# A change to a kernel

A Trainium2 kernel in Tile for eight cores. Each change is traced through the code before it is run; then its result is given, and at the end why.

## The inputs

From the reference program:

~~~python
kernel_name = 'mk_flamingo_gated_d1_seqx_r4_28e059'
~~~

The reference program's inputs, by name, type and shape, before any split over the cores:

~~~text
x: bfloat16 [16, 256, 512]
ctx_2048: bfloat16 [16, 256, 512]
g_xattn: bfloat16 [1]
g_ffn: bfloat16 [1]
L0_xattn_time_decay: bfloat16 [512]
L0_xattn_time_first: bfloat16 [512]
L0_ffn_router: bfloat16 [512, 8]
L0_ffn_w_up_gate: bfloat16 [8, 512, 704]
L0_ffn_w_down: bfloat16 [8, 352, 512]
L0_ffn_shared_w_up_gate: bfloat16 [512, 2816]
L0_ffn_shared_w_down: bfloat16 [1408, 512]
~~~

## The kernel

This version passes the check below.

~~~python
from concourse import bass, mybir
from concourse.masks import make_identity
from concourse.libnrt import TRN2_NUM_CORES_PER_NODE, PhysicalAddress, get_dma_mask_from_physical, logical_to_physical_core_id
AF = mybir.ActivationFunctionType
ALU = mybir.AluOpType
AX = mybir.AxisListType
F32 = mybir.dt.float32
BF = mybir.dt.bfloat16
U32 = mybir.dt.uint32
I32 = mybir.dt.int32
P = 128
D = 512
T = 256
E = 8
I = 352
J = 1408
CAP = 1280.0
SHIFT = 20.0
W = 130
NT = 15
NS = 12
NODE = TRN2_NUM_CORES_PER_NODE
def routes(node_id_4):
    phys = [logical_to_physical_core_id(lg, node_id_4, trn_type="TRN2") for lg in range(NODE)]
    return {phys[lg]: (lg % 8, phys[lg - lg % 8]) for lg in range(NODE)}
def input_shard_spec():
    c = ("core_a", "core_b", "hbm")
    return {"x": (c, None, None), "ctx_2048": (c, None, None)}
def kernel(tc, ins, outs):
    nc = tc.nc
    out = outs[0]
    pid = nc.partition_id()
    groups = [list(range(8))]
    with (
        tc.sbuf_pool(name="const", bufs=1) as cp,
        tc.sbuf_pool(name="wts", bufs=1) as wp,
        tc.sbuf_pool(name="wk", bufs=1) as sp,
        tc.sbuf_pool(name="wk2", bufs=2) as sp2,
        tc.sbuf_pool(name="wk4", bufs=3) as sp4,
        tc.psum_pool(name="ps", bufs=2) as pp,
    ):
        ep_cm = tc.sbuf_pool(name='early', bufs=1)
        ep = ep_cm.__enter__()
        x_sb = ep.tile([P, 4, D], BF, name="x_sb")
        v_sb = ep.tile([P, 4, D], BF, name="v_sb")
        td = cp.tile([P, 4], BF, name="td")
        tf = cp.tile([P, 4], BF, name="tf")
        gg = cp.tile([P, 2], BF, name="gg")
        rt = cp.tile([P, 4, E], BF, name="rt")
        for h in range(2):
            nc.sync.dma_start(out=x_sb[:, h, :], in_=ins["x"][0, h * P:(h + 1) * P, :])
        nc.sync.dma_start(out=td[:], in_=ins["L0_xattn_time_decay"][:].rearrange("(c p) -> p c", p=P))
        nc.sync.dma_start(out=tf[:], in_=ins["L0_xattn_time_first"][:].rearrange("(c p) -> p c", p=P))
        nc.sync.dma_start(out=x_sb[:, 2:4, :], in_=ins["x"][1].rearrange("(h p) d -> p h d", p=P))
        for b in range(2):
            nc.sync.dma_start(out=v_sb[:, 2 * b:2 * b + 2, :], in_=ins["ctx_2048"][b].rearrange("(h p) d -> p h d", p=P))
        nc.sync.dma_start(out=gg[:, 0:1], in_=ins["g_xattn"][:].unsqueeze(0).broadcast_to([P, 1]))
        nc.sync.dma_start(out=gg[:, 1:2], in_=ins["g_ffn"][:].unsqueeze(0).broadcast_to([P, 1]))
        nc.sync.dma_start(out=rt[:], in_=ins["L0_ffn_router"].rearrange("(c p) e -> p c e", p=P))
        wsu = wp.tile([P, 4, 2 * J], BF, name="wsu")
        for c in range(4):
            nc.sync.dma_start(out=wsu[:, c, :], in_=ins["L0_ffn_shared_w_up_gate"][c * P:(c + 1) * P, :])
        wsd = wp.tile([P, 11, D], BF, name="wsd")
        WU = 4 * 2 * I
        weu = wp.tile([P, E * WU], BF, name="weu")
        wed = wp.tile([P, E * 3 * D], BF, name="wed")
        xnd = nc.dram_tensor("xnd", [4 * P, D], BF)
        obuf = nc.dram_tensor("obuf", [NT * P, D], BF)
        loads = []
        for e in range(E):
            w3 = e * 3 * D
            for dst, src in ((weu[:, e * WU:(e + 1) * WU].rearrange("p (c m) -> p c m", c=4),
                              ins["L0_ffn_w_up_gate"][e].rearrange("(c p) m -> p c m", p=P)),
                             (wed[:, w3:w3 + 2 * D].rearrange("p (c d) -> p c d", c=2),
                              ins["L0_ffn_w_down"][e, 0:256, :].rearrange("(c p) d -> p c d", p=P)),
                             (wed[0:96, w3 + 2 * D:w3 + 3 * D], ins["L0_ffn_w_down"][e, 256:352, :])):
                loads.append(nc.sync.dma_start(out=dst, in_=src).ins)
        loads.append(nc.sync.dma_start(out=wsd[:], in_=ins["L0_ffn_shared_w_down"].rearrange("(c p) d -> p c d", p=P)).ins)
        nc.scalar.preload_act_table_set("natural_log_exp_and_others")
        nosync = mybir.DependencyInfo(mybir.DependencyClass.NoSync, mybir.DependencyReason.DATA)
        tp_cm = tc.sbuf_pool(name='tmp', bufs=2)
        tp = tp_cm.__enter__()
        zz = cp.tile([P, D], BF, name="zz")
        nc.vector.memset(zz[:], 0.0)
        idf = cp.tile([P, P], F32, name="idf")
        make_identity(nc, idf[:])
        idb = cp.tile([P, P], BF, name="idb")
        make_identity(nc, idb[:])
        epst = cp.tile([P, 1], F32, name="epst")
        nc.gpsimd.memset(epst[:], 1e-5)
        mh = cp.tile([P, 4], F32, name="mh")
        nc.gpsimd.memset(mh[:], -0.5)
        EEs = [tp.tile([P, 2, 2, 4, W], BF, name="EE") for b in range(2)]
        for EE in EEs:
            nc.gpsimd.memset(EE[:, :, :, :, 0:1], 0.0)
        ew = cp.tile([P, 4], F32, name="ew")
        nc.scalar.activation(ew[:], td[:], AF.Exp)
        nc.scalar.activation(ew[:], ew[:], AF.Exp, scale=-1.0)
        uab = cp.tile([P, 2, 4], F32, name="uab")
        nc.gpsimd.tensor_scalar(uab[:, 0, :], tf[:], -1.0, 0.0, op0=ALU.mult, op1=ALU.min)
        nc.gpsimd.tensor_scalar(uab[:, 1, :], tf[:], 0.0, None, op0=ALU.min)
        AB = cp.tile([P, 2, 4], F32, name="AB")
        ab_exp = nc.scalar.activation(AB[:], uab[:], AF.Exp)
        EW = ep.tile([P, 2, 4, W], F32, name="EW")
        for h in range(2):
            nc.gpsimd.tensor_copy(EW[:, h], ew[:].unsqueeze(2).broadcast_to([P, 4, W]))
            nc.gpsimd.memset(EW[:, h, :, 0:3 - h], 0.0)
        dg = ep.tile([P, 2, 4, P], BF, name="dg")
        for c in range(4):
            for j in range(2):
                nc.gpsimd.tensor_scalar(dg[:, j, c, :], idb[:], AB[:, j, c:c + 1], None, op0=ALU.mult)
        ltri = cp.tile([P, 8, 8], F32, name="ltri")
        nc.gpsimd.memset(ltri[:], 1.0)
        nc.gpsimd.affine_select(out=ltri[:], in_=ltri[:], pattern=[[1, 8], [-1, 8]], compare_op=ALU.is_gt,
                                fill=0.0, base=0, channel_multiplier=0)
        tri = cp.tile([P, P], BF, name="tri")
        nc.gpsimd.memset(tri[:], 1.0)
        nc.gpsimd.affine_select(out=tri[:], in_=tri[:], pattern=[[1, P]], compare_op=ALU.is_gt,
                                fill=0.0, base=0, channel_multiplier=-1)
        ones = cp.tile([P, P], BF, name="ones")
        nc.gpsimd.memset(ones[:], 1.0)
        iota8 = cp.tile([P, 8], F32, name="iota8")
        nc.gpsimd.iota(iota8[:], pattern=[[1, 8]], base=0, channel_multiplier=0, allow_small_or_imprecise_dtypes=True)
        iota16 = cp.tile([P, 16], F32, name="iota16")
        nc.gpsimd.iota(iota16[:], pattern=[[1, 16]], base=0, channel_multiplier=0, allow_small_or_imprecise_dtypes=True)
        iotap = cp.tile([P, 1], F32, name="iotap")
        nc.gpsimd.iota(iotap[:], pattern=[[0, 1]], base=0, channel_multiplier=1, allow_small_or_imprecise_dtypes=True)
        thr = cp.tile([P, 8, 4], F32, name="thr")
        nc.gpsimd.iota(thr[:], pattern=[[0, 8], [128, 4]], base=0, channel_multiplier=0, allow_small_or_imprecise_dtypes=True)
        ttc = cp.tile([P, 4, 2, 16], F32, name="ttc")
        nc.gpsimd.iota(ttc[:], pattern=[[1, 4], [0, 2], [0, 16]], base=0, channel_multiplier=0, allow_small_or_imprecise_dtypes=True)
        io1 = cp.tile([P, P], F32, name="io1")
        nc.gpsimd.iota(io1[:], pattern=[[1, P]], base=0, channel_multiplier=0, allow_small_or_imprecise_dtypes=True)
        iota128 = cp.tile([P, P], BF, name="iota128")
        nc.gpsimd.tensor_copy(iota128[:], io1[:])
        NX = 4
        Xb = [cp.tile([P, D], BF, name="Xb%d" % i) for i in range(NX)]
        for X in Xb:
            nc.gpsimd.memset(X[:], 0.0)
        x2 = sp.tile([P, 4, D], F32, name="x2")
        xnr = sp.tile([P, 4, D], BF, name="xnr")
        xnT = sp.tile([P, 4, 512], BF, name="xnT")
        lg = sp.tile([P, 4, E], F32, name="lg")
        hT = sp.tile([P, 11, 512], BF, name="hT")
        tg = cp.tile([P, 2], F32, name="tg")
        sync = mybir.DependencyInfo(mybir.DependencyClass.Sync, mybir.DependencyReason.DATA)
        def load_after(i, inst):
            tc.add_manual_dep(loads[i], inst.name, sync, reason="weights needed later")
        chain, pchain, achain = [], [], []
        def ordered(ch):
            def add(bi):
                if ch:
                    tc.add_manual_dep(bi.ins, ch[-1].name, nosync, reason="order of the WKV steps")
                ch.append(bi.ins)
                return bi
            return add
        dve, pool, act = ordered(chain), ordered(pchain), ordered(achain)
        achain.append(ab_exp.ins)
        last_exp = []
        warm = pp.tile([P, D], F32, name="warm", tag="pd")
        def keep_warm(n, after=None):
            for i in range(n):
                m = nc.tensor.matmul(warm[:], lhsT=zz[:, 0:P], rhs=zz[:], start=True, stop=True)
                if after is not None:
                    tc.add_manual_dep(m.ins, after.name, nosync, reason="between the WKV steps")
        mvs, rss, ks, vTs, vts, kTs, kms = [], [], [], [], [], {}, []
        for b in range(2):
            mvs.append(cp.tile([P, 2, 2], F32, name="mva%d" % b))
            rss.append(cp.tile([P, 2], F32, name="rsa%d" % b))
            ks.append(ks[0] if b else ep.tile([P, 2, D], F32, name="k_sb"))
            kms.append(cp.tile([P, 4], F32, name="km%d" % b))
            vTs.append(tp.tile([P, 4, T], BF, name="vs"))
        def ln_bn(b, h):
            st = sp2.tile([P, 6], F32, name="sta")
            dve(nc.vector.bn_stats(st[:], x_sb[:, 2 * b + h, :]))
            nc.vector.bn_aggr(mvs[b][:, h, :], st[:])
        def ln_rs(b):
            act(nc.scalar.activation(rss[b][:], mvs[b][:, :, 1], AF.Ln, bias=epst[:]))
            act(nc.scalar.activation(rss[b][:], rss[b][:], AF.Exp, scale=-0.5))
        def ln_k(b, h):
            dve(nc.vector.tensor_scalar(ks[b][:, h, :], x_sb[:, 2 * b + h, :], mvs[b][:, h, 0:1], rss[b][:, h:h + 1],
                                        op0=ALU.subtract, op1=ALU.mult))
        def ln_k_act(b, h):
            nm = sp2.tile([P, 1], F32, name="nma")
            dve(nc.vector.scalar_tensor_tensor(nm[:], mvs[b][:, h, 0:1], -1.0, rss[b][:, h:h + 1], op0=ALU.mult, op1=ALU.mult))
            act(nc.scalar.activation(ks[b][:, h, :], x_sb[:, 2 * b + h, :], AF.Identity, bias=nm[:], scale=rss[b][:, h:h + 1]))
        def v_t(b):
            vT = pp.tile([P, 4, T], BF, name="vT", tag="pa")
            for c in range(4):
                for h in range(2):
                    t = nc.tensor.transpose(vT[:, c, h * P:(h + 1) * P], v_sb[:, 2 * b + h, c * P:(c + 1) * P], idb[:])
            vts.append(vT)
            return t.ins
        def v_copy(b):
            act(nc.scalar.copy(vTs[b][:], vts[b][:]))
        def k_t(b):
            for cc in range(2):
                kTs[b, cc] = pp.tile([P, 2, 2, P], F32, name="kT", tag="pb" if b == 0 else "pc")
            for cc in range(2):
                for h in range(2):
                    for c2 in range(2):
                        c = 2 * cc + c2
                        t = nc.tensor.transpose(kTs[b, cc][:, c2, h, :], ks[b][:, h, c * P:(c + 1) * P], idf[:])
            return t.ins
        def k_max(b, cc):
            sl = slice(2 * cc, 2 * cc + 2)
            dve(nc.vector.tensor_reduce(kms[b][:, sl], kTs[b, cc][:].rearrange("p c h t -> p c (h t)"), axis=AX.X, op=ALU.max))
            dve(nc.vector.tensor_scalar(kms[b][:, sl], kms[b][:, sl], -1.0, SHIFT, op0=ALU.mult, op1=ALU.add))
        def k_exp(b, cc):
            for c2 in range(2):
                c = 2 * cc + c2
                last_exp.append(act(nc.scalar.activation(EEs[b][:, :, 0, c, 2:W], kTs[b, cc][:, c2], AF.Exp, bias=kms[b][:, c:c + 1])).ins)
        def wkv_ev(b, h):
            (dve if (b, h) == (0, 0) else pool)((nc.vector if (b, h) == (0, 0) else nc.gpsimd).tensor_mul(EEs[b][:, h, 1, :, 2:W], EEs[b][:, h, 0, :, 2:W], vTs[b][:, :, h * P:(h + 1) * P]))
        Ss, nds, xs, rs_ = {}, {}, {}, {}
        first_nd, up_mm = {}, []
        def wkv_scan(tt, a):
            b, h = tt // 2, tt % 2
            EE = EEs[b]
            src = EE[:, 0, a, :, 2:3] if h == 0 else Ss[tt - 1][:, a, :, W - 1:W]
            dve(nc.vector.tensor_copy(EE[:, h, a, :, 1:2], src))
            if a == 0:
                Ss[tt] = tp.tile([P, 2, 4, W], BF, name="S")
            S = Ss[tt]
            dve(nc.vector.tensor_tensor_scan(S[:, a].rearrange("p c t -> p (c t)"), EW[:, h].rearrange("p c t -> p (c t)"),
                                             EE[:, h, a].rearrange("p c t -> p (c t)"), 0.0, op0=ALU.mult, op1=ALU.add))
            ps = nds[tt, a] = pp.tile([P, D], F32, name="nd%d" % a, tag="pb")
            for c in range(4):
                m = nc.tensor.matmul(ps[:, c * P:(c + 1) * P], lhsT=S[:, a, c, 1:W - 1], rhs=dg[:, 0, c, :], start=True, stop=False)
                if c == 0:
                    first_nd[tt, a] = m.ins
                t = nc.tensor.matmul(ps[:, c * P:(c + 1) * P], lhsT=EE[:, h, a, c, 2:W], rhs=dg[:, 1, c, :], start=False, stop=True)
            if a == 0:
                r = rs_[tt] = tp.tile([P, D], F32, name="r")
                act(nc.scalar.activation(r[:], ps[:], AF.Ln))
                last_exp.append(act(nc.scalar.activation(r[:], r[:], AF.Exp, scale=-1.0)).ins)
            return t.ins
        def wkv_y(tt):
            r = rs_[tt]
            y = tp.tile([P, D], F32, name="y")
            dve(nc.vector.scalar_tensor_tensor(y[:], nds[tt, 1][:], tg[:, 0:1], r[:], op0=ALU.mult, op1=ALU.mult))
            if tt in (0, 3):
                dve(nc.vector.tensor_add(x2[:, tt, :], y[:], x_sb[:, tt, :]))
            else:
                pool(nc.gpsimd.tensor_add(x2[:, tt, :], y[:], x_sb[:, tt, :]))
        def wkv_bn(tt):
            mv = sp.tile([P, 1, 2], F32, name="mvb%d" % tt)
            st = sp2.tile([P, 6], F32, name="stb")
            dve(nc.vector.bn_stats(st[:], x2[:, tt, :]))
            dve(nc.vector.bn_aggr(mv[:, 0, :], st[:]))
            rs = sp.tile([P, 1], F32, name="rsb%d" % tt)
            dve(nc.vector.tensor_scalar_add(rs[:], mv[:, 0, 1:2], 1e-5))
            pool(nc.gpsimd.tensor_tensor(rs[:], rs[:], mh[:, 0:1], op=ALU.pow))
            xs[tt] = (mv, rs)
        def wkv_fin(tt):
            mv, rs = xs[tt]
            if tt in (0, 1, 3):
                xn = dve(nc.vector.tensor_scalar(xnr[:, tt, :], x2[:, tt, :], mv[:, 0, 0:1], rs[:], op0=ALU.subtract, op1=ALU.mult))
                if tt == 3:
                    load_after(3 * 5, xn.ins)
            else:
                nm = sp2.tile([P, 1], F32, name="nmb")
                dve(nc.vector.scalar_tensor_tensor(nm[:], mv[:, 0, 0:1], -1.0, rs[:], op0=ALU.mult, op1=ALU.mult))
                act(nc.scalar.activation(xnr[:, tt, :], x2[:, tt, :], AF.Identity, bias=nm[:], scale=rs[:]))
            nc.gpsimd.dma_start(out=xnd[tt * P:(tt + 1) * P, :], in_=xnr[:, tt, :])
            xT = pp.tile([P, 4, P], BF, name="xT", tag="pa")
            for c in range(4):
                nc.tensor.transpose(xT[:, c, :], xnr[:, tt, c * P:(c + 1) * P], idb[:])
            nc.scalar.copy(xnT[:, :, tt * P:(tt + 1) * P], xT[:])
            lp = pp.tile([P, E], F32, name="lp", tag="pa")
            for c in range(4):
                nc.tensor.matmul(lp[:], lhsT=xnT[:, c, tt * P:(tt + 1) * P], rhs=rt[:, c, :], start=(c == 0), stop=(c == 3))
            nc.vector.tensor_copy(lg[:, tt, :], lp[:])
        def shared_up(tt, groups=((0, 4), (4, 4), (8, 3))):
            for j0, n in groups:
                gp = pp.tile([P, 4, P], F32, name="gp", tag="pc")
                up = pp.tile([P, 4, P], F32, name="up", tag="pd")
                for dst, off in ((gp, 0), (up, J)):
                    for j in range(n):
                        for c in range(4):
                            m = nc.tensor.matmul(dst[:, j, :], lhsT=wsu[:, c, off + (j0 + j) * P:off + (j0 + j + 1) * P],
                                             rhs=xnT[:, c, tt * P:(tt + 1) * P], start=(c == 0), stop=(c == 3))
                            up_mm.append(m.ins)
                late = tt == 0 or (tt == 1 and j0 < 8)
                if late:
                    gc = sp.tile([P, 4, P], BF, name="gc%d_%d" % (tt, j0))
                    nc.scalar.copy(gc[:, 0:n, :], gp[:, 0:n, :])
                    gp = gc
                sg = sp2.tile([P, 4, P], BF, name="sg")
                si = nc.scalar.activation(sg[:, 0:n, :], gp[:, 0:n, :], AF.Silu)
                for le in last_exp[-1:]:
                    tc.add_manual_dep(si.ins, le.name, mybir.DependencyInfo(mybir.DependencyClass.NoSync, mybir.DependencyReason.DATA),
                                  reason="one activation table switch")
                hs = hT[:, j0:j0 + n, tt * P:(tt + 1) * P]
                if tt < 2:
                    nc.scalar.copy(hs, up[:, 0:n, :])
                    nc.gpsimd.tensor_mul(hs, sg[:, 0:n, :], hs)
                else:
                    m = nc.vector.tensor_mul(hs, sg[:, 0:n, :], up[:, 0:n, :])
                    tc.add_manual_dep(m.ins, xi_done[0].name, nosync, reason="the routed tiles wait for the slots")
        tail = ordered([])
        def shared_down(tt, dst):
            dp = pp.tile([P, D], F32, name="dp", tag="pb")
            for j in range(11):
                nc.tensor.matmul(dp[:], lhsT=hT[:, j, tt * P:(tt + 1) * P], rhs=wsd[:, j, :], start=(j == 0), stop=(j == 10))
            if dst is not None:
                tail(nc.vector.scalar_tensor_tensor(dst, dp[:], tg[:, 1:2], x2[:, tt, :], op0=ALU.mult, op1=ALU.add))
            return dp
        keep_warm(10)
        ln_bn(0, 0)
        ln_bn(0, 1)
        ln_rs(0)
        ln_k_act(0, 1)
        ln_k(0, 0)
        k_t(0)
        t = v_t(0)
        keep_warm(6, t)
        ln_bn(1, 0)
        ln_bn(1, 1)
        v_copy(0)
        ln_rs(1)
        for cc in range(2):
            k_max(0, cc)
            k_exp(0, cc)
        ln_k_act(1, 0)
        ln_k_act(1, 1)
        t = wkv_scan(0, 0)
        k_t(1)
        v_t(1)
        keep_warm(2, t)
        tq = cp.tile([P, 2], F32, name="tq")
        dve(nc.vector.tensor_scalar(tq[:], gg[:], 15.0, -15.0, op0=ALU.min, op1=ALU.max))
        act(nc.scalar.activation(tq[:], tq[:], AF.Exp, scale=2.0))
        v_copy(1)
        wkv_ev(0, 0)
        t = wkv_scan(0, 1)
        keep_warm(15, t)
        dve(nc.vector.tensor_scalar_add(tq[:], tq[:], 1.0))
        k_max(1, 0)
        k_exp(1, 0)
        dve(nc.vector.reciprocal(tq[:], tq[:]))
        dve(nc.vector.tensor_scalar(tg[:], tq[:], -2.0, 1.0, op0=ALU.mult, op1=ALU.add))
        wkv_ev(0, 1)
        wkv_y(0)
        wkv_bn(0)
        k_max(1, 1)
        k_exp(1, 1)
        wkv_fin(0)
        wkv_scan(1, 0)
        wkv_scan(1, 1)
        wkv_ev(1, 0)
        wkv_scan(2, 0)
        wkv_y(1)
        wkv_scan(2, 1)
        wkv_ev(1, 1)
        wkv_bn(1)
        wkv_scan(3, 0)
        wkv_fin(1)
        wkv_y(2)
        wkv_scan(3, 1)
        wkv_bn(2)
        wkv_y(3)
        wkv_fin(2)
        wkv_bn(3)
        wkv_fin(3)
        tp_cm.__exit__(None, None, None)
        ep_cm.__exit__(None, None, None)
        xi_done = []
        rp_cm = tc.sbuf_pool(name='rcv', bufs=1)
        rp = rp_cm.__enter__()
        m8 = sp.tile([P, 4, 8], F32, name="m8")
        i8 = sp.tile([P, 4, 8], U32, name="i8")
        TX = sp.tile([P, 4, 2, 3, 8], BF, name="TX")
        A = TX[:, :, :, 2, :]
        As = sp.tile([P, 4, 8], BF, name="As")
        C = sp.tile([P, 4, 8], F32, name="C")
        pr = sp.tile([P, 4, 2, 8], F32, name="pr")
        rk = sp.tile([P, 4, 2], F32, name="rk")
        P1 = sp.tile([P, 4, 2, P], BF, name="P1")
        cnt = sp.tile([P, 8], F32, name="cnt")
        ix = pp.tile([P, 3, 8], F32, name="ix", tag="pb")
        for t0, t1 in ((0, 2), (2, 4)):
            n = t1 - t0
            g = slice(t0, t1)
            for tt in range(t0, t1):
                nc.vector.max(m8[:, tt, :], lg[:, tt, :])
                nc.vector.max_index(i8[:, tt, :], m8[:, tt, :], lg[:, tt, :])
            nc.vector.tensor_tensor(A[:, g], iota8[:].unsqueeze(1).unsqueeze(1).broadcast_to([P, n, 2, 8]),
                                    i8[:, g, 0:2].unsqueeze(3).broadcast_to([P, n, 2, 8]), op=ALU.is_equal)
            nc.vector.tensor_add(As[:, g], A[:, g, 0, :], A[:, g, 1, :])
            cps = pp.tile([P, 3, 8], F32, name="cps", tag="pa")
            for i, tt in enumerate(range(t0, t1)):
                for t2 in range(tt):
                    nc.tensor.matmul(cps[:, i, :], lhsT=ones[:], rhs=As[:, t2, :], start=(t2 == 0), stop=False)
                nc.tensor.matmul(cps[:, i, :], lhsT=tri[:], rhs=As[:, tt, :], start=(tt == 0), stop=True)
            if t1 == 4:
                for tt in range(4):
                    nc.tensor.matmul(cps[:, 2, :], lhsT=ones[:], rhs=As[:, tt, :], start=(tt == 0), stop=(tt == 3))
            nc.vector.tensor_scalar(TX[:, g, :, 0, :], A[:, g], iotap[:], None, op0=ALU.mult)
            nc.vector.tensor_tensor(TX[:, g, :, 1, :], A[:, g], ttc[:, g, :, 0:8], op=ALU.mult)
            nc.vector.tensor_mul(pr[:, g], A[:, g], cps[:, 0:n, :].unsqueeze(2).broadcast_to([P, n, 2, 8]))
            nc.vector.tensor_reduce(rk[:, g], pr[:, g], axis=AX.X, op=ALU.add)
            for tt in range(t0, t1):
                for k in range(2):
                    nc.vector.tensor_scalar(P1[:, tt, k, :], iota128[:], rk[:, tt, k:k + 1], None, op0=ALU.is_equal)
                    nc.tensor.matmul(ix[:], lhsT=P1[:, tt, k, :], rhs=TX[:, tt, k], start=(tt + k == 0), stop=(tt + k == 4))
            nc.vector.tensor_copy(C[:, g], cps[:, 0:n, :])
            if t1 == 4:
                nc.vector.tensor_copy(cnt[:], cps[:, 2, :])
        def slot_tokens(ix, n, name):
            xa = sp.tile([P, 8], F32, name="xa" + name)
            xb = sp.tile([P, 8], F32, name="xb" + name)
            xl = sp.tile([P, 8], F32, name="xl" + name)
            xi = sp.tile([P, 8], I32, name="xi" + name)
            nc.vector.tensor_copy(xl[:, 0:n], ix[:, 0])
            nc.vector.scalar_tensor_tensor(xa[:, 0:n], ix[:, 1], 128.0, xl[:, 0:n], op0=ALU.mult, op1=ALU.add)
            nc.vector.tensor_scalar(xb[:, 0:n], ix[:, 2], -65536.0, 65536.0, op0=ALU.mult, op1=ALU.add)
            return nc.vector.tensor_add(xi[:, 0:n], xa[:, 0:n], xb[:, 0:n]), xi
        last, xi_a = slot_tokens(ix, 8, "a")
        xi_done.append(last.ins)
        g4 = sp.tile([P, 8, 3], F32, name="g4")
        nt = sp.tile([P, 8], F32, name="nt")
        nc.vector.tensor_tensor(g4[:], cnt[:].unsqueeze(2).broadcast_to([P, 8, 3]), thr[:, :, 1:4], op=ALU.is_gt)
        nc.vector.tensor_reduce(nt[:], g4[:], axis=AX.X, op=ALU.add)
        tm = sp.tile([P, 8, 8], F32, name="tm")
        nc.vector.tensor_mul(tm[:], ltri[:], nt[:].unsqueeze(1).broadcast_to([P, 8, 8]))
        tb = sp.tile([P, 8], F32, name="tb")
        nc.vector.tensor_reduce(tb[:], tm[:], axis=AX.X, op=ALU.add)
        nc.vector.tensor_scalar_add(tb[:], tb[:], 8.0)
        te = sp.tile([P, 8], F32, name="te")
        nc.vector.tensor_add(te[:], tb[:], nt[:])
        ge = sp.tile([P, 16, 8], F32, name="ge")
        nc.vector.tensor_tensor(ge[:], te[:].unsqueeze(1).broadcast_to([P, 16, 8]),
                                iota16[:].unsqueeze(2).broadcast_to([P, 16, 8]), op=ALU.is_le)
        et = sp.tile([P, 16], F32, name="et")
        nc.vector.tensor_reduce(et[:], ge[:], axis=AX.X, op=ALU.add)
        eti = sp.tile([P, 16], I32, name="eti")
        nc.vector.tensor_single_scalar(eti[:, 0:15], et[:, 0:15], 7.0, op=ALU.min)
        nc.vector.tensor_copy(eti[:, 15:16], te[:, 7:8])
        gj = sp.tile([P, 4, 2, 3], F32, name="gj")
        jj = sp.tile([P, 4, 2], F32, name="jj")
        rp_ = sp.tile([P, 4, 2], F32, name="rp_")
        nc.vector.tensor_tensor(gj[:], rk[:].unsqueeze(3).broadcast_to([P, 4, 2, 3]),
                                thr[:, :, 1:4].rearrange("p (a b) c -> p a b c", b=2), op=ALU.is_ge)
        nc.vector.tensor_reduce(jj[:], gj[:], axis=AX.X, op=ALU.add)
        nc.vector.scalar_tensor_tensor(rp_[:], jj[:], -128.0, rk[:], op0=ALU.mult, op1=ALU.add)
        tx = sp.tile([P, 8], F32, name="tx")
        nc.vector.scalar_tensor_tensor(tx[:], tb[:], -1.0, iota8[:], op0=ALU.add, op1=ALU.subtract)
        tl = sp.tile([P, 4, 2], F32, name="tl")
        nc.vector.tensor_mul(pr[:], A, tx[:].unsqueeze(1).unsqueeze(1).broadcast_to([P, 4, 2, 8]))
        nc.vector.tensor_reduce(tl[:], pr[:], axis=AX.X, op=ALU.add)
        nc.vector.tensor_mul(tl[:], tl[:], gj[:, :, :, 0])
        nc.vector.tensor_add(tl[:], tl[:], jj[:])
        nc.vector.tensor_tensor(tl[:], tl[:], i8[:, :, 0:2], op=ALU.add)
        slo = sp.tile([P, 4, 2], I32, name="slo")
        nc.vector.scalar_tensor_tensor(slo[:], tl[:], 128.0, rp_[:], op0=ALU.mult, op1=ALU.add)
        T1 = sp.tile([P, 4, 2, 3, 7], BF, name="T1")
        nc.vector.tensor_tensor(T1[:, :, :, 2, :], iota16[:, 8:15].unsqueeze(1).unsqueeze(1).broadcast_to([P, 4, 2, 7]),
                                tl[:].unsqueeze(3).broadcast_to([P, 4, 2, 7]), op=ALU.is_equal)
        nc.vector.tensor_scalar(T1[:, :, :, 0, :], T1[:, :, :, 2, :], iotap[:], None, op0=ALU.mult)
        nc.vector.tensor_tensor(T1[:, :, :, 1, :], T1[:, :, :, 2, :], ttc[:, :, :, 0:7], op=ALU.mult)
        P2 = rp.tile([P, 4, 2, P], BF, name="P2")
        def extra_slots():
            ix2 = pp.tile([P, 3, 7], F32, name="ix2", tag="pa")
            for tt in range(4):
                for k in range(2):
                    nc.vector.tensor_scalar(P2[:, tt, k, :], iota128[:], rp_[:, tt, k:k + 1], None, op0=ALU.is_equal)
                    nc.tensor.matmul(ix2[:], lhsT=P2[:, tt, k, :], rhs=T1[:, tt, k], start=(tt + k == 0), stop=(tt + k == 4))
            return slot_tokens(ix2, 7, "b")[1]
        def rows(t):
            xi = xi_a[:, t:t + 1] if t < 8 else xi_b[0][:, t - 8:t - 7]
            X = Xb[t % NX]
            g = nc.gpsimd.indirect_dma_start(out=X[:], out_offset=None, in_=xnd[:, :],
                                             in_offset=bass.IndirectOffsetOnAxis(xi, 0),
                                             bounds_check=4 * P - 1, oob_is_err=False)
            if t in (2, 4, 5):
                load_after(3 * {2: 6, 4: 7, 5: 8}[t], g.ins)
        def stage_x(t, st):
            if t < NS:
                rows(t)
            st["e"] = t if t < 8 else nc.tensor.value_load(eti[0:1, t:t + 1], min_val=0, max_val=7)
            X = Xb[t % NX]
            xp = pp.tile([P, 4, P], BF, name="xp", tag="pa")
            for c in range(4):
                nc.tensor.transpose(xp[:, c, :], X[:, c * P:(c + 1) * P], idb[:])
            st["XT"] = XT = sp4.tile([P, 4, P], BF, name="XT")
            nc.vector.tensor_copy(XT[:], xp[:])
        def cols(e, size, off, n):
            return slice(e * size + off, e * size + off + n) if isinstance(e, int) else bass.ds(e * size + off, n)
        def stage_gu(st):
            e, XT = st["e"], st["XT"]
            gp = pp.tile([P, I], F32, name="gp", tag="pc")
            up = pp.tile([P, I], F32, name="up", tag="pd")
            for dst, off in ((gp, 0), (up, I)):
                for c in range(4):
                    nc.tensor.matmul(dst[:], lhsT=XT[:, c, :], rhs=weu[:, cols(e, WU, c * 2 * I + off, I)], start=(c == 0), stop=(c == 3))
            sg = sp4.tile([P, I], BF, name="sgr")
            nc.scalar.activation(sg[:], gp[:], AF.Silu)
            st["hE"] = hE = sp4.tile([P, I], BF, name="hE")
            nc.vector.tensor_mul(hE[:], sg[:], up[:])
        def stage_t(st):
            hE = st["hE"]
            hp = pp.tile([P, 3, P], BF, name="hp", tag="pa")
            for j in range(3):
                n = 128 if j < 2 else 96
                nc.tensor.transpose(hp[:n, j, :], hE[:, j * P:j * P + n], idb[:])
            st["hX"] = hX = sp4.tile([P, 3, P], BF, name="hX")
            nc.vector.tensor_copy(hX[:, 0:2], hp[:, 0:2])
            nc.vector.tensor_copy(hX[:96, 2], hp[:96, 2])
        def stage_d(t, st):
            e, hX = st["e"], st["hX"]
            dp = pp.tile([P, D], F32, name="dp", tag="pb")
            for j in range(3):
                n = 128 if j < 2 else 96
                nc.tensor.matmul(dp[:], lhsT=hX[:n, j, :], rhs=wed[:n, cols(e, 3 * D, j * D, D)], start=(j == 0), stop=(j == 2))
            O = sp4.tile([P, D], BF, name="O")
            nc.scalar.copy(O[:], dp[:])
            nc.sync.dma_start(out=obuf[t * P:(t + 1) * P, :], in_=O[:])
        def steps(t0, t1, i, st):
            if t0 <= i < t1:
                st[i] = {}
                stage_x(i, st[i])
            if t0 <= i - 1 < t1:
                stage_gu(st[i - 1])
            if t0 <= i - 2 < t1:
                stage_t(st[i - 2])
            if t0 <= i - 3 < t1:
                stage_d(i - 3, st[i - 3])
        def routed(t0, t1):
            st = {}
            for i in range(t0, t1 + 3):
                steps(t0, t1, i, st)
        def capacity():
            allc = sp.tile([P, 8, 8], F32, name="allc")
            with tc.collective(replica_groups=groups, shared_outs=[allc[:]], sems=1) as cc:
                (recv,) = cc.sems
                inc = cc.remote_dma_broadcast_einops(allc[:], cnt[:], remote_sem=recv, repeat="R p f -> S p R f")
                cc.wait_inc(recv, inc, acquire=[allc[:]])
            gm = sp.tile([P, 8, 8], F32, name="gm")
            nc.vector.tensor_mul(gm[:], allc[:].rearrange("p r e -> p e r"),
                                 ltri[:, bass.ds(pid, 1), :].broadcast_to([P, 8, 8]))
            G = sp.tile([P, 8], F32, name="G")
            nc.vector.tensor_reduce(G[:], gm[:], axis=AX.X, op=ALU.add)
            val = sp.tile([P, 4, 8], F32, name="val")
            nc.vector.tensor_add(val[:], C[:], G[:].unsqueeze(1).broadcast_to([P, 4, 8]))
            nc.vector.tensor_single_scalar(val[:], val[:], CAP, op=ALU.is_lt)
            w = sp.tile([P, 4, 2], F32, name="w")
            dl = sp.tile([P, 4], F32, name="dl")
            nc.vector.tensor_sub(dl[:], m8[:, :, 0], m8[:, :, 1])
            nc.scalar.activation(dl[:], dl[:], AF.Tanh, scale=0.5)
            nc.vector.tensor_scalar(w[:, :, 0], dl[:], 0.5, 0.5, op0=ALU.mult, op1=ALU.add)
            nc.vector.tensor_scalar(w[:, :, 1], dl[:], -0.5, 0.5, op0=ALU.mult, op1=ALU.add)
            vk = sp.tile([P, 4, 2], F32, name="vk")
            nc.vector.tensor_mul(pr[:], A[:], val[:].unsqueeze(2).broadcast_to([P, 4, 2, 8]))
            nc.vector.tensor_reduce(vk[:], pr[:], axis=AX.X, op=ALU.add)
            nc.vector.tensor_mul(w[:], w[:], vk[:])
            nc.vector.tensor_scalar(w[:], w[:], tg[:, 1:2], None, op0=ALU.mult)
            return w
        xi_b = []
        st = {}
        shared_up(0)
        for (tt, a), k in {(1, 0): 3, (1, 1): 14, (2, 0): 26, (2, 1): 47, (3, 0): 68}.items():
            tc.add_manual_dep(first_nd[tt, a], up_mm[k].name, nosync, reason="the scan takes that long")
        shared_up(1)
        shared_up(2, ((0, 4), (4, 4)))
        for i in range(NS):
            if i == 1:
                shared_up(2, ((8, 3),))
            if i == 3:
                xi_b.append(extra_slots())
                w = capacity()
            if i == 11:
                shared_down(0, x2[:, 0, :])
            steps(0, NS, i, st)
        ntot = nc.values_load(eti[0:1, 15:16], min_val=0, max_val=NT)
        ov = out.rearrange("(r b) (h p) d -> p r (b h) d", r=8, p=P)
        every = [rp.tile([P, 8, D], BF, name="every%d" % tt) for tt in range(4)]
        same = routes(0) == routes(1)
        with tc.collective(replica_groups=groups, shared_outs=[t[:] for t in every], sems=4) as cc:
            O2 = {}
            def choices(tt, tiles):
                for k in range(2):
                    O2[tt, k] = rp.tile([P, D], BF, name="O%d_%d" % (tt, k))
                    nc.gpsimd.indirect_dma_start(out=O2[tt, k][:], out_offset=None, in_=obuf[0:tiles * P, :],
                                                 in_offset=bass.IndirectOffsetOnAxis(slo[:, tt, k:k + 1], 0),
                                                 bounds_check=tiles * P - 1, oob_is_err=False)
            def combine(tt):
                tail(nc.vector.scalar_tensor_tensor(x2[:, tt, :], O2[tt, 0][:], w[:, tt, 0:1], x2[:, tt, :], op0=ALU.mult, op1=ALU.add))
                dst = O2[tt, 1][:] if tt == 0 else x2[:, tt, :]
                tail(nc.vector.scalar_tensor_tensor(dst, O2[tt, 1][:], w[:, tt, 1:2], x2[:, tt, :], op0=ALU.mult, op1=ALU.add))
                if tt:
                    dp = shared_down(tt, None)
                    tail(nc.vector.scalar_tensor_tensor(O2[tt, 1][:], dp[:], tg[:, 1:2], x2[:, tt, :], op0=ALU.mult, op1=ALU.add))
            def send(tt):
                for arm in tc.SwitchCoreId([mybir.EngineType.Pool], n=NODE if same else 4 * NODE):
                    me = arm.pa.phys
                    rank, root = routes(arm.node_id_4 & 1)[me]
                    pa = PhysicalAddress.from_phys(root)
                    mask = get_dma_mask_from_physical(me, root)
                    cc.remote_dma(every[tt][:, rank, :], O2[tt, 1][:], remote_sem=cc.sems[tt], pid=pa.pnc,
                                  routing_id=pa.rid, dma_engine_mask=mask)
                    if rank == 0:
                        phys = {r: p for p, (r, q) in routes(arm.node_id_4 & 1).items() if q == root}
                        n = sum(bin(get_dma_mask_from_physical(phys[r], root)).count("1") for r in range(8))
                        cc.wait_inc(cc.sems[tt], n, acquire=[every[tt][:]])
                        if tt == 0:
                            nc.gpsimd.dma_start(out=ov[:, :, tt, :], in_=every[tt][:])
            choices(0, 8)
            combine(0)
            for t in range(NS, NT):
                rows(t)
            send(0)
            for i in range(12, NS + 3):
                steps(0, NS, i, st)
            with tc.If(ntot > NS):
                routed(NS, NS + 1)
                with tc.If(ntot > NS + 1):
                    routed(NS + 1, NT)
            for tt in range(1, 4):
                choices(tt, NT)
            combine(1)
            combine(2)
            shared_up(3)
            combine(3)
            for tt in range(1, 4):
                send(tt)
            with tc.If(pid < 1):
                for tt in range(1, 4):
                    nc.sync.dma_start(out=ov[:, :, tt, :], in_=every[tt][:])
        rp_cm.__exit__(None, None, None)
~~~

## The check

Each version is built for the chip and then run in the instruction-level simulator with its race detector on. The run must end, and the outputs must be finite and agree with the reference within bounds. A version can fail by a data race, a semaphore race, a deadlock, NaN or inf, wrong values, a read of memory that it has not written, or a refusal by the build. The simulator fills memory that was never written with NaN and refuses most reads of bytes that still belong to an earlier tile. Tile gives a tile its slot at its first write; tiles of one tag take their slots in the order in which the code first writes them, while other ready work may be reordered; a deadlock over slots is found when the kernel is built.

## Change 1, to the kernel above

~~~diff
--- before.py
+++ after.py
@@ -584,12 +584,12 @@
                     nc.gpsimd.indirect_dma_start(out=O2[tt, k][:], out_offset=None, in_=obuf[0:tiles * P, :],
                                                  in_offset=bass.IndirectOffsetOnAxis(slo[:, tt, k:k + 1], 0),
                                                  bounds_check=tiles * P - 1, oob_is_err=False)
-            def combine(tt):
+            def combine(tt, dp=None):
                 tail(nc.vector.scalar_tensor_tensor(x2[:, tt, :], O2[tt, 0][:], w[:, tt, 0:1], x2[:, tt, :], op0=ALU.mult, op1=ALU.add))
                 dst = O2[tt, 1][:] if tt == 0 else x2[:, tt, :]
                 tail(nc.vector.scalar_tensor_tensor(dst, O2[tt, 1][:], w[:, tt, 1:2], x2[:, tt, :], op0=ALU.mult, op1=ALU.add))
                 if tt:
-                    dp = shared_down(tt, None)
+                    dp = dp or shared_down(tt, None)
                     tail(nc.vector.scalar_tensor_tensor(O2[tt, 1][:], dp[:], tg[:, 1:2], x2[:, tt, :], op0=ALU.mult, op1=ALU.add))
             def send(tt):
                 for arm in tc.SwitchCoreId([mybir.EngineType.Pool], n=NODE if same else 4 * NODE):
@@ -612,13 +612,14 @@
             send(0)
             for i in range(12, NS + 3):
                 steps(0, NS, i, st)
+            d1 = shared_down(1, None)
             with tc.If(ntot > NS):
                 routed(NS, NS + 1)
                 with tc.If(ntot > NS + 1):
                     routed(NS + 1, NT)
             for tt in range(1, 4):
                 choices(tt, NT)
-            combine(1)
+            combine(1, d1)
             combine(2)
             shared_up(3)
             combine(3)
~~~

### Trace

1. The hunks in order.
 - Hunk 1 gives `combine` an argument `dp=None`. `dp = dp or shared_down(tt, None)` then uses a passed PSUM tile or makes one. Touched: tag "pb", `hT`, `wsd`, `O2[tt, 1]`, `x2`, `tg`.
 - Hunk 2 adds `d1 = shared_down(1, None)` after the static steps and before `tc.If(ntot > NS)`, and passes it on with `combine(1, d1)`. Touched: one [P, 512] F32 tile of tag "pb", live across both If blocks.

2. Are the operands of the moved matmuls written first? `shared_down(1, None)` runs 11 matmuls with `lhsT=hT[:, j, 128:256]` and `rhs=wsd[:, j, :]`. `shared_up(1)` wrote all 11 slices of those columns (j0 = 0, 4, 8 with 4, 4, 3), by `nc.scalar.copy(hs, ...)` and then `nc.gpsimd.tensor_mul(hs, ...)`, long before in program order. `wsd` comes from the last entry of `loads`, and `shared_down(0, ...)` already reads it at i == 11. Both reads follow tracked writes.

3. Shape and bank. `dp` is [128, 512] F32, 2048 bytes per partition, exactly one bank. The pool "ps" has tags pa, pb, pc, pd with two slots each: 8 banks, as before. The first matmul has `start=(j == 0)`, the last `stop=(j == 10)`, and no other group enters that bank while the tile lives. The Trainium skill's PSUM page says a start clears bits over its own 2 KiB bank, so later starts in the other pb bank leave the finished sum alone.

4. Does the long life of `d1` starve tag "pb"? First writes run: i = 11 `shared_down(0)` and then dp of tile 8, i = 12 tile 9, i = 13 tile 10, i = 14 tile 11, then `d1`, then tile 12 inside the outer If, tiles 13 and 14 inside the inner, then combine(2) and combine(3). When `d1` asks, tile 10 is freed by `nc.scalar.copy(O[:], dp[:])`, which needs nothing from `d1`.

5. Say `d1` takes slot 0 and tile 11 holds slot 1. Tile 12 takes slot 1 after the copy of tile 11. Tile 13 takes slot 1 after the copy of tile 12, in program order earlier and in the outer block. Tile 14 takes slot 1 after the copy of tile 13. Slots come from a free pool, so a third tile need not return to slot 0. A strict rotation would give tile 13 the slot of `d1`, whose reader comes after the If; the allocation is by free slots, not by turn, which removes that cycle.

6. Can one remaining slot still deadlock inside the inner block? `routed(13, 15)` runs i = 13..17: `stage_d(13)` at i = 16, `stage_d(14)` at i = 17. The copy of tile 13 on the Scalar engine depends on three matmuls of tile 13 only. The O ring has three slots and empties by sync DMA. Tile 14's matmul then starts. Overlap is lost, but nothing waits backwards.

7. The reader of `d1`. `combine(1, d1)` issues two updates of `x2[:, 1, :]`, after the gathers of `choices(1, NT)`, then `scalar_tensor_tensor(O2[1, 1][:], dp[:], tg[:, 1:2], x2[:, 1, :])`. It has one PSUM tensor input, the other in SBUF, as VectorE permits. The `tail` chain already holds combine(0) before it. combine(2) can take slot 1 while `d1` is held; combine(3) takes whichever is freed.

8. If the branches are skipped, does the wait survive? The producer matmuls and the reader both lie outside the Ifs, so the dependence is unconditional. No semaphore of the collective moves, and `send(0)` on Pool needs nothing from `d1`.

9. Does `dp or ...` select properly? For tt = 1 it receives the tile object that `pp.tile` returned, the same object later indexed as `dp[:]`. For tt = 2 and 3 it receives None and calls `shared_down`. The truth method of the tile class is not printed; nothing shows it to be false. For tt = 0 the branch is not entered.

10. Values and neighbours. `shared_up(3)` writes columns 384 to 511 of `hT`, disjoint from those read by `d1`. On the Tensor engine `d1` follows tile 11's down matmuls; its data is the same as when made later, since no line rewrites columns 128 to 255.

11. Weighing: the riskiest new thing is one pb bank pinned across the dynamic blocks. Free-slot allocation and the copies `nc.scalar.copy(O[:], dp[:])` inside the blocks let the other bank serve tiles 12 to 14. A slot deadlock is the leading remaining risk. The forecast is a pass.

Verdict before the run: it passes the check (chance of passing: 82 in 100).

### Result

The version deadlocked.

~~~text
concourse.bass_interp.DeadlockException: Deadlock detected!
Tile dp_2316 (needed by I-2278, BassTileConditionalBlock from kernel.py::616) is waiting for a slot of tag 'pb' of pool 'ps' (bufs=2); only 1 of that tag's slots is held (by dp_2266), but this control-flow block can't start until as many are free as its body uses.
If the tiles on a line above must be live at the same time, raise bufs= for their tag or give some of them another tag.
Core 0, ins I-2415, InstDMACopy from kernel.py::584 deadlocked waiting for instruction I-2411, InstDMACopy from kernel.py::518 to complete in instruction I-2415
Core 0, ins I-2415, InstDMACopy from kernel.py::584 deadlocked waiting for instruction I-2322, InstDMACopy from kernel.py::518 to complete in instruction I-2415
Core 0, ins I-2427, InstDMACopy from kernel.py::584 deadlocked waiting for instruction I-2411, InstDM
~~~

## Trying a fix

The message puts I-2278 at line 616, the outer `with tc.If(ntot > NS):`. That block starts only when as many pb slots are free as its body uses. The body makes three `dp` tiles (12, 13, 14), so it uses both slots of bufs=2. The held dp_2266 is likely `d1`: its matmuls run before the block, but its only reader is in `combine(1, d1)`, after it. Block and reader therefore wait for each other; the cut lines at 584 and 518 are gathers waiting behind. `d1 = shared_down(1, None)` set it off. A repair can read the early sum out of PSUM before the If. Adding it into `x2[:, 1, :]`, as tile 0 does, needs no new buffer; `combine(1)` must then skip its own shared term. No other PSUM tile is left open across the blocks.

~~~diff
--- before.py
+++ after.py
@@ -585,10 +585,10 @@
                                                  in_offset=bass.IndirectOffsetOnAxis(slo[:, tt, k:k + 1], 0),
                                                  bounds_check=tiles * P - 1, oob_is_err=False)
-            def combine(tt, dp=None):
+            def combine(tt):
                 tail(nc.vector.scalar_tensor_tensor(x2[:, tt, :], O2[tt, 0][:], w[:, tt, 0:1], x2[:, tt, :], op0=ALU.mult, op1=ALU.add))
-                dst = O2[tt, 1][:] if tt == 0 else x2[:, tt, :]
+                dst = O2[tt, 1][:] if tt < 2 else x2[:, tt, :]
                 tail(nc.vector.scalar_tensor_tensor(dst, O2[tt, 1][:], w[:, tt, 1:2], x2[:, tt, :], op0=ALU.mult, op1=ALU.add))
-                if tt:
-                    dp = dp or shared_down(tt, None)
+                if tt > 1:
+                    dp = shared_down(tt, None)
                     tail(nc.vector.scalar_tensor_tensor(O2[tt, 1][:], dp[:], tg[:, 1:2], x2[:, tt, :], op0=ALU.mult, op1=ALU.add))
             def send(tt):
@@ -613,5 +613,5 @@
             for i in range(12, NS + 3):
                 steps(0, NS, i, st)
-            d1 = shared_down(1, None)
+            shared_down(1, x2[:, 1, :])
             with tc.If(ntot > NS):
                 routed(NS, NS + 1)
@@ -620,5 +620,5 @@
             for tt in range(1, 4):
                 choices(tt, NT)
-            combine(1, d1)
+            combine(1)
             combine(2)
             shared_up(3)
~~~

The early bank now has its reader before the If, so both pb slots can be free when the block starts. The `tail` chain puts this reader after `combine(0)`, whose gathers need only tiles 0 to 7, so no circle returns. The sum is the same three terms in another F32 order, written once to `O2[1, 1]`. No SBUF or PSUM is added. The remaining risk is an unseen scheduling wait around that tail link, which looks small. Chance of passing: 93 in 100.

The patched version passed the check.

The run confirms that closing the shared sum before the If removes the deadlock. It cures the fault and keeps the early matmuls; only the order of the F32 sum changes. The patched version was not run on a chip. The first try calls both cited lines gathers: 584 is `nc.gpsimd.indirect_dma_start(out=O2[tt, k][:], ...`, but 518 is the store `nc.sync.dma_start(out=obuf[t * P:(t + 1) * P, :], in_=O[:])` in `stage_d`. The sum has four terms, not three: the old `x2[:, 1, :]`, the two weighted routed rows and the shared product.

## Why change 1 failed

The rule comes from the message: a control-flow block, here the outer `tc.If`, starts only when as many slots of a tag are free as its whole body uses. What closes the cycle is `obuf`: in `tail`, the reader of `d1` follows updates that read `choices(1, NT)`, whose gathers need the body's stores. It could therefore not run ahead of the block. Before the change, `dp = shared_down(tt, None)` in `combine` came after the If, so no "pb" tile was held across it.

On a chip. The build stops while the instructions are being ordered, so no program exists and nothing reaches a chip.

The trace in hindsight. Step 6 went wrong. It asked whether one remaining slot could deadlock and answered from "The copy of tile 13 on the Scalar engine depends on three matmuls of tile 13 only", running the body one tile at a time. It assumed that the body takes slots singly as it proceeds. Step 5 has the same fault: choosing free slots rather than turns does not help when the block asks for its slots on entry. Step 11 repeated the assumption, though it rightly ranked a slot deadlock as the leading risk.

Step 8 noted that both ends lie outside the Ifs, but took this only as proof that the dependence was unconditional. The same placement was the warning: a write before the block and the only reader after it. The patched version keeps the write there and moves the reader before the block.

To carry over. When a change keeps a tile live across a control-flow block, count the slots of its tag that the whole body needs against those free at entry, rather than walking the body tile by tile. Then check whether the tile's last reader depends, directly or through other instructions, on anything in that body.
